# A change to a kernel

A Trainium2 kernel in Tile. Each change is traced through the code before it is run; then its result is given, and at the end why.

## The inputs

From the reference program:

~~~python
kernel_name = 'mk_seq_preln_d2_jaxref_r8_4ccac1'
~~~

The reference program's inputs, by name, type and shape:

~~~text
L0_attn_x: float32 [4, 1024, 128]
L0_attn_cpe1_w: float32 [128, 1, 3]
L0_attn_cpe1_b: float32 [128]
L0_attn_norm1_g: float32 [128]
L0_attn_norm1_b: float32 [128]
L0_attn_in_w: float32 [128, 128]
L0_attn_in_b: float32 [128]
L0_attn_actp_w: float32 [128, 128]
L0_attn_actp_b: float32 [128]
L0_attn_dwc_w: float32 [128, 1, 3]
L0_attn_dwc_b: float32 [128]
L0_attn_qk_w: float32 [128, 256]
L0_attn_qk_b: float32 [256]
L0_attn_lepe_w: float32 [128, 1, 3]
L0_attn_lepe_b: float32 [128]
L0_attn_out_w: float32 [128, 128]
L0_attn_out_b: float32 [128]
L0_attn_cpe2_w: float32 [128, 1, 3]
L0_attn_cpe2_b: float32 [128]
L0_attn_norm2_g: float32 [128]
L0_attn_norm2_b: float32 [128]
L0_attn_fc1_w: float32 [128, 512]
L0_attn_fc1_b: float32 [512]
L0_attn_fc2_w: float32 [512, 128]
L0_attn_fc2_b: float32 [128]
L0_ffn_centroids: float32 [64, 128]
L0_ffn_expert_biases: float32 [64]
L0_ffn_Ws_up: float32 [128, 64]
L0_ffn_Ws_down: float32 [64, 128]
L0_ffn_W_up: float32 [64, 128, 64]
L0_ffn_W_down: float32 [64, 64, 128]
L1_attn_Wq: float32 [128, 128]
L1_attn_Wk: float32 [128, 128]
L1_attn_Wv: float32 [128, 128]
L1_attn_Wo: float32 [128, 128]
L1_attn_bo: float32 [128]
L1_ffn_centroids: float32 [8, 128]
L1_ffn_ln_g: float32 [128]
L1_ffn_ln_b: float32 [128]
L1_ffn_w1: float32 [8, 128, 512]
L1_ffn_b1: float32 [8, 512]
L1_ffn_w2: float32 [8, 512, 128]
L1_ffn_b2: float32 [8, 128]
~~~

## The kernel

This version passes the check below. Parts that the changes do not touch are left out, as marked.

~~~python
from contextlib import ExitStack
import numpy as np
import ml_dtypes
import concourse.bacc as _bacc
import concourse.bass as bass
import concourse.tile as _tile
from concourse import mybir
from concourse.bass_utils import run_bass_kernel_spmd as _run
F32 = mybir.dt.float32
BF = mybir.dt.bfloat16
U32 = mybir.dt.uint32
AF = mybir.ActivationFunctionType
ALU = mybir.AluOpType
AX = mybir.AxisListType
PSUM = bass.MemoryType.PSUM
B, N, C, H, HD = 4, 1024, 128, 16, 8
T = B * N
NT = N // 128
EPS = 1e-5
NEG = -1e30
ECOLS = 8192
POLY = (-0.037, 0.481, -2.3, 4.917, -1.791)
VEC = ["cpe1_0", "cpe1_1", "cpe1_2", "cpe1_b", "dwc_0", "dwc_1", "dwc_2", "dwc_b",
# ... lines 24 to 26 left out
VI = {k: i for i, k in enumerate(VEC)}
WM = {}
# ... lines 29 to 33 left out
WMN = _o
ROWS = ["k_b", "fc2_b", "bo"] + [f"b2_{e}" for e in range(8)]
class Alloc:
    def __init__(self, pool):
        self.pool = pool
        self.n = 0
    def __call__(self, shape, dt=F32, tag=None, bufs=None):
        self.n += 1
        kw = {} if bufs is None else {"bufs": bufs}
        return self.pool.tile(list(shape), dt, tag=tag or f"u{self.n}", name=f"{tag or 'u'}_{self.n}", **kw)
class K:
    def __init__(self, tc, a, ctx):
        self.tc, self.a, self.nc = tc, a, tc.nc
        self.sb = Alloc(ctx.enter_context(tc.tile_pool(name="sb", bufs=1)))
        self.ps = Alloc(ctx.enter_context(tc.tile_pool(name="ps", bufs=1, space=PSUM)))
        self.dr = Alloc(ctx.enter_context(tc.tile_pool(name="dr", bufs=1, space=bass.MemoryType.DRAM)))
    def consts(self):
        nc, sb, a = self.nc, self.sb, self.a
        self.xv = a["x"].rearrange("(t p) c -> p t c", p=128)
        self.X = {}
# ... lines 54 to 57 left out
        self.rows = sb([128, 3 * C], F32, tag="rows")
        D = nc.sync.dma_start
        D(out=self.ident, in_=a["ident"])
        D(out=self.vec, in_=a["vec"])
        nq = WM["Wq"][0]
        D(out=self.wm[:, :nq], in_=a["wm"][:, :nq])
        D(out=self.rows, in_=a["rows"][0:3].rearrange("r c -> (r c)").partition_broadcast(128))
        self.rope = sb([128, 2, 128], F32, tag="rope")
        D(out=self.rope, in_=a["rope"])
        self.hm = sb([128, 128 + 16], F32, tag="hm")
        D(out=self.hm, in_=a["hm"])
        D(out=self.wm[:, nq:], in_=a["wm"][:, nq:])
        self.identb = sb([128, 128], BF, tag="identb")
        D(out=self.identb, in_=a["identb"])
        self.masks = sb([128, 2, 128], BF, tag="masks")
        D(out=self.masks, in_=a["masks"])
        self.eb = sb([128, 64], F32, tag="eb")
        D(out=self.eb, in_=a["eb"].partition_broadcast(128))
        self.wsd = sb([64, 128], F32, tag="wsd")
        D(out=self.wsd, in_=a["wsd"])
# ... lines 78 to 92 left out
    def att_consts(self):
        nc = self.nc
        one = self.E[0:3, :N // 2].bitcast(BF)
        nc.gpsimd.memset(one, 1.0)
        for t in self.va:
            nc.gpsimd.memset(t[:, :, :, 8:9], 1.0)
        for t in self.qst + self.q2st:
            nc.gpsimd.memset(t, 0.0)
        for r in range(2):
            nc.gpsimd.memset(self.kst[r * 64 + 32:r * 64 + 64], 0.0)
            nc.sync.dma_start(out=self.kst[r * 64 + 48:r * 64 + 51], in_=one.unsqueeze(1).broadcast_to([3, 8, N]))
    def load_x(self, b):
        self.X[b] = self.sb([128, NT, C], F32, tag="X", bufs=3)
        self.nc.sync.dma_start(out=self.X[b], in_=self.xv[:, b * NT:(b + 1) * NT])
    def v(self, name):
        return self.vec[:, VI[name]:VI[name] + 1]
    def w(self, name, lo=0, n=None):
        o, m = WM[name]
        return self.wm[:, o + lo:o + lo + (n or m)]
    def row(self, name):
        i = ROWS.index(name)
        return self.rows[:, i * C:(i + 1) * C]
    def ln_stats(self, src, n, tag):
        nc = self.nc
        st = self.sb([128, n, 6], F32, tag=tag + "st", bufs=2)
        mv = self.sb([128, n, 2], F32, tag=tag + "mv", bufs=2)
        for i in range(n):
            nc.vector.bn_stats(st[:, i], src[i])
            nc.vector.bn_aggr(mv[:, i], st[:, i])
        rs = self.sb([128, n], F32, tag=tag + "rs", bufs=2)
        nc.gpsimd.tensor_scalar(rs, mv[:, :, 1], EPS, None, op0=ALU.add)
        nc.gpsimd.tensor_tensor(rs, rs, self.mhalf[:, :n], op=ALU.pow)
        return mv, rs
    def norm_T(self, src, n, tag, evac):
        nc = self.nc
        mv, rs = self.ln_stats(src, n, tag)
        for i0 in range(0, n, 4):
            p = self.ps([128, 512], F32, tag="mm", bufs=2)
            for i in range(i0, i0 + 4):
                y = self.sb([128, 128], F32, tag="lny", bufs=3)
                nc.vector.tensor_scalar(y, src[i], mv[:, i, 0:1], rs[:, i:i + 1], op0=ALU.subtract, op1=ALU.mult)
                nc.tensor.transpose(p[:, (i - i0) * 128:(i - i0 + 1) * 128], y, self.ident)
            evac(p, i0)
    def conv(self, out, src, name, scale=None, bias=None, lo=0, n=N):
        nc = self.nc
        o = out[:, lo:lo + n]
        s1 = scale if scale is not None else self.v(name + "_1")
        if bias is None:
            nc.vector.tensor_scalar(o, src[:, 1 + lo:1 + lo + n], s1, None, op0=ALU.mult)
        else:
            nc.vector.tensor_scalar(o, src[:, 1 + lo:1 + lo + n], s1, bias, op0=ALU.mult, op1=ALU.add)
        nc.vector.scalar_tensor_tensor(o, src[:, lo:lo + n], self.v(name + "_0"), o, op0=ALU.mult, op1=ALU.add)
        nc.vector.scalar_tensor_tensor(o, src[:, 2 + lo:2 + lo + n], self.v(name + "_2"), o, op0=ALU.mult, op1=ALU.add)
    def padded(self, tag):
        t = self.sb([128, N + 2], F32, tag=tag)
        self.nc.gpsimd.memset(t[:, 0:1], 0.0)
        self.nc.gpsimd.memset(t[:, N + 1:N + 2], 0.0)
        return t
    SETS = {"A": "natural_log_exp_and_others", "B": "exp_and_others", "G": "gelu_and_others", "T": "gelu_apprx_tanh_and_others"}
    def after(self, later, earlier):
        self.tc.add_manual_dep(later, earlier.name, mybir.DependencyInfo(mybir.DependencyClass.NoSync, mybir.DependencyReason.DATA),
                               reason="activation table order")
    def table(self, t):
        if self.tab == t:
            return
        p = self.nc.scalar.preload_act_table_set(self.SETS[t]).ins
        for i in self.bound + (self.exps_open if t in "GT" else []):
            self.after(p, i)
        if t in "GT":
            self.exps_open = []
        if self.pre is not None:
            self.after(p, self.pre)
        self.bound = []
        if self.tab in (None, "G"):
            self.pre_e = p
        self.tab, self.pre = t, p
    def act(self, kind, *args, **kw):
        i = self.nc.scalar.activation(*args, **kw).ins
        if kind == "E":
            assert self.tab in ("A", "B")
            self.exps_open.append(i)
            self.after(i, self.pre_e)
        else:
            assert self.tab == kind, (self.tab, kind)
            self.bound.append(i)
            self.after(i, self.pre)
    def mm(self, shape=(128, 512), dt=F32):
        return self.ps(list(shape), dt, tag="mm", bufs=2)
    def silu(self, out, u, u_sc, bias, t):
        nc = self.nc
        self.act('B', t, u, AF.Tanh, bias=u_sc, scale=0.5)
        nc.vector.tensor_scalar(out, u, bias, 0.5, op0=ALU.add, op1=ALU.mult)
        nc.vector.scalar_tensor_tensor(out, t, 1.0, out, op0=ALU.add, op1=ALU.mult)
    def mlla(self, b):
        nc, sb = self.nc, self.sb
        mm = self.mm
        V = nc.vector
        halves = ((0, 512), (512, 512))
        yield "A", 1
        X = self.X[b]
# ... lines 193 to 197 left out
        x1 = sb([128, N], F32, tag="x1")
# ... lines 199 to 212 left out
        for lo, n in halves:
# ... lines 214 to 217 left out
        for lo, n in halves:
# ... lines 219 to 221 left out
            t = sb([128, 512], F32, tag="el", bufs=2)
# ... lines 223 to 227 left out
        for lo, n in halves:
            yield "B", 1
            t = sb([128, 512], F32, tag="el", bufs=2)
# ... lines 231 to 250 left out
            e = sb([128, 512], F32, tag="el", bufs=2)
# ... lines 252 to 271 left out
        for lo, n in halves:
# ... lines 273 to 275 left out
            e = sb([128, 512], F32, tag="el", bufs=2)
# ... lines 277 to 291 left out
        at = sb([128, N], F32, tag="vt")
        for h, (lo, n) in enumerate(halves):
# ... lines 294 to 307 left out
        for lo, n in halves:
# ... lines 309 to 313 left out
        x3 = sb([128, N], F32, tag="x1")
# ... lines 315 to 329 left out
        for h, (lo, n) in enumerate(halves):
# ... lines 331 to 344 left out
    def router(self, b, c):
        nc, sb = self.nc, self.sb
        V = nc.vector
        yield "A", 1
        X = self.X[b]
# ... lines 350 to 360 left out
        V.tensor_tensor(bi, ap, self.eb.unsqueeze(1).broadcast_to([128, 4, 64]), op=ALU.add)
        self.act('E', sg, ap, AF.Exp, scale=-1.0)
        V.tensor_scalar(sg, sg, 1.0, None, op0=ALU.add)
# ... lines 364 to 368 left out
        V.tensor_tensor(rp, rp, bi, op=ALU.not_equal)
        V.tensor_tensor(sg, sg, rp, op=ALU.mult)
        sm = sb([128, 4], F32, tag="r_sm")
        V.tensor_reduce(sm, sg, axis=AX.X, op=ALU.add)
        V.tensor_scalar(sm, sm, 1e-8, None, op0=ALU.add)
        V.reciprocal(sm, sm)
        V.scalar_tensor_tensor(sg, sg, 0.5, sm.unsqueeze(2).broadcast_to([128, 4, 64]), op0=ALU.mult, op1=ALU.mult)
        yield "A", 1
        tp = self.mm((64, 512))
        for i in range(4):
            nc.tensor.transpose(tp[:, i * 128:(i + 1) * 128], sg[:, i], self.ident)
        cw = sb([64, 512], F32, tag="el", bufs=2)
# ... lines 381 to 383 left out
    def experts(self, b, c):
        nc, sb, ps = self.nc, self.sb, self.ps
        cwd = self.cwd[c]
        wr = hd = None
        for p in range(33):
            yield "B", 2
            if p == 0:
                xf = self.xf[c]
                acc = ps([128, 512], F32, tag="acc")
                if b == 0:
                    E = self.E
# ... lines 395 to 401 left out
                    cwr = [sb([128, N], F32, tag=t) for t in ("x1", "act", "kt")]
# ... lines 403 to 416 left out
            t = sb([128, 512], F32, tag="el", bufs=2) if b else sb([128, 1024], F32, tag="L", bufs=2)[:, :512]
# ... lines 418 to 427 left out
        y = sb([128, 512], F32, tag="el", bufs=2)
# ... lines 429 to 434 left out
    def moe(self, b):
        self.xf = {}
        yield from self.router(b, 0)
        yield from self.router(b, 1)
        yield from self.experts(b, 0)
        yield from self.experts(b, 1)
        self.ready = b
    def side(self):
        for b in range(1, B):
            yield from self.moe(b)
            if b + 1 < B:
                self.load_x(b + 1)
                yield from self.mlla(b + 1)
    def parts(self, x, key, lo, n):
        nc, sb = self.nc, self.sb
        G = nc.gpsimd
# ... lines 451 to 458 left out
        for c, pt, m in runs:
            src = p[:, :m, :n] if pt is None else p[:, pt:pt + 1, :n].broadcast_to([128, m, n])
            nc.sync.dma_start(out=o[:, c:c + m], in_=src)
    def stack(self, dst, key, lo, n):
        v = self.scr[key].rearrange("(t r d) c n -> r (d c) t n", t=8, r=2)
        for r in range(2):
            d = dst[r * 64:r * 64 + 48]
            self.nc.sync.dma_start(out=d if key == "k" else d[:, :, r], in_=v[r, :, :, lo:lo + n])
    def att_proj(self, b):
        nc, sb = self.nc, self.sb
        X = self.X[b]
        self.qf = sb([128, N], F32, tag="qf")
        for h in range(2):
            lo = h * 512
            xa = sb([128, 512], F32, tag="xa", bufs=2)
            self.norm_T([X[:, h * 4 + i] for i in range(4)], 4, "ln", lambda p, i0: nc.scalar.copy(xa, p))
            p = self.mm()
            nc.tensor.matmul(p, lhsT=self.w("Wk"), rhs=xa, start=True, stop=True)
            kf = sb([128, 512], F32, tag="kf")
            nc.scalar.mul(kf, p, float(1.0 / np.sqrt(HD)))
            self.parts(kf, "k", lo, 512)
            p = self.mm()
            nc.tensor.matmul(p, lhsT=self.w("Wq"), rhs=xa, start=True, stop=True)
            nc.scalar.copy(self.qf[:, lo:lo + 512], p)
            self.parts(self.qf[:, lo:lo + 512], "q", lo, 512)
            p = self.mm((128, 4, H, 8))
            for i in range(4):
                nc.tensor.matmul(p[:, i].rearrange("p h d -> p (h d)"), lhsT=xa[:, i * 128:(i + 1) * 128],
                                 rhs=self.w("Wv"), start=True, stop=True)
            nc.vector.tensor_copy(self.va[b % 2][:, h * 4:h * 4 + 4, :, 0:8], p)
    def fill(self, ib, hp, off):
        nc, ps = self.nc, self.ps
        n = 128 * (ib + 1)
        qs = self.qst[ib // 2 % 2]
        qsl = slice(ib % 2 * 128, ib % 2 * 128 + 128)
        if n <= 512:
            t = ps([128, 2, 512], F32, tag="big", bufs=2)
            S = [t[:, 0, :n], t[:, 1, :n]]
        else:
            S = [ps([128, 1024], F32, tag="big", bufs=2)[:, :n] for _ in range(2)]
# ... lines 499 to 506 left out
        for r in range(2):
            h = 2 * hp + r
            nc.vector.tensor_scalar(self.E[:, off + r * n:off + (r + 1) * n], S[r], 1.0, None, op0=ALU.mult, op1=ALU.max,
                                    accum_out=st["m"][:, h:h + 1])
        nc.gpsimd.tensor_scalar(st["nm"][:, 2 * hp:2 * hp + 2], st["m"][:, 2 * hp:2 * hp + 2], -1.0, 0.0, op0=ALU.mult, op1=ALU.add)
    def exps(self, ib, hp, off):
        n = 128 * (ib + 1)
        st = self.st[ib]
        for r in range(2):
            h = 2 * hp + r
            e = self.E[:, off + r * n:off + (r + 1) * n]
            self.act('E', e, e, AF.Exp, bias=st["nm"][:, h:h + 1], accum_out=st["Z"][:, h:h + 1])
        self.nc.gpsimd.tensor_scalar(st["Zs"][:, 2 * hp:2 * hp + 2], st["Z"][:, 2 * hp:2 * hp + 2], 1e-9, 0.0, op0=ALU.mult, op1=ALU.add)
    def lns(self, ib, hp, off):
        n = 128 * (ib + 1)
        st = self.st[ib]
        for r in range(2):
            h = 2 * hp + r
            e = self.E[:, off + r * n:off + (r + 1) * n]
            L = self.sb([128, 1024], F32, tag="L", bufs=2)[:, :n]
            self.act('A', L, e, AF.Ln, bias=st["Zs"][:, h:h + 1])
            self.nc.vector.tensor_tensor_reduce(L, e, L, 1.0, 0.0, op0=ALU.mult, op1=ALU.add, accum_out=st["A"][:, h:h + 1])
    def stats(self, ib):
        self.st[ib] = {k: self.sb([128, H], F32, tag="st" + k, bufs=3) for k in ("m", "nm", "Z", "Zs", "A")}
    def entropy(self, ib):
        nc, sb = self.nc, self.sb
        st = self.st[ib]
        V, G = nc.vector, nc.gpsimd
        isl = slice(ib * 128, ib * 128 + 128)
        rz, Hh, pl, be = (sb([128, H], F32, tag=f"s{i}", bufs=2) for i in range(4))
        V.reciprocal(rz, st["Z"])
        self.act('A', Hh, st["Z"], AF.Ln)
        V.tensor_tensor(rz, st["A"], rz, op=ALU.mult)
        V.tensor_tensor(Hh, Hh, rz, op=ALU.subtract)
        V.tensor_scalar(pl, Hh, POLY[0], POLY[1], op0=ALU.mult, op1=ALU.add)
        V.tensor_tensor(pl, pl, Hh, op=ALU.mult)
        V.scalar_tensor_tensor(pl, pl, POLY[2], Hh, op0=ALU.add, op1=ALU.mult)
        V.scalar_tensor_tensor(pl, pl, POLY[3], Hh, op0=ALU.add, op1=ALU.mult)
        V.tensor_scalar(be, Hh, 0.5, None, op0=ALU.is_gt)
        V.scalar_tensor_tensor(pl, pl, POLY[4], be, op0=ALU.add, op1=ALU.mult)
        V.tensor_scalar(be, pl, 1.0, None, op0=ALU.max)
        bmb = sb([128, 2, 3, 8], BF, tag="s5", bufs=2)
        r0 = sb([128, 2, 8], F32, tag="s6", bufs=2)
        G.tensor_tensor(r0, be.rearrange("p (t r) -> p r t", r=2), st["nm"].rearrange("p (t r) -> p r t", r=2), op=ALU.mult)
        G.tensor_copy(bmb[:, :, 0], r0)
        G.tensor_tensor(r0, r0, bmb[:, :, 0], op=ALU.subtract)
        G.tensor_copy(bmb[:, :, 1], r0)
        G.tensor_tensor(bmb[:, :, 2], r0, bmb[:, :, 1], op=ALU.subtract)
        pb = self.big()
        tp = pb[:48, 512:576].bitcast(BF)
        nc.tensor.transpose(tp, bmb.rearrange("p r a t -> p (r a t)"), self.identb)
        ts = sb([48, 128], BF, tag="s7", bufs=2)
        V.tensor_copy(ts, tp)
        nc.sync.dma_start(out=self.bms.rearrange("r a t n -> (r a t) n")[:, isl], in_=ts)
        bb = sb([128, H, 8], F32, tag="s8")
        G.tensor_copy(bb, be.unsqueeze(2).broadcast_to([128, H, 8]))
        bp = pb[:, :128]
        nc.tensor.transpose(bp, bb.rearrange("p h d -> p (h d)"), self.ident)
        q2 = sb([128, 128], F32, tag="s8")
        V.tensor_tensor(q2, self.qf[:, isl], bp, op=ALU.mult)
        self.parts(q2, "Q", ib * 128, 128)
        if ib % 2 == 0:
            qt = ib // 2
            d = self.q2st[qt % 2]
            self.stack(d, "Q", qt * 256, 256)
            for r in range(2):
                nc.sync.dma_start(out=d[r * 64 + 48:r * 64 + 51, :, r], in_=self.bms[r, :, :, qt * 256:qt * 256 + 256])
    def p2(self, b, qt, g, jb):
        nc, sb, ps = self.nc, self.sb, self.ps
        nj = 2 * qt + 2
        if jb == 0:
            if g == 0:
                self.ots = sb([128, 4, 256], F32, tag="ots")
            self.ot = ps([128, 256], F32, tag="ot")
            nc.tensor.matmul(self.ot, lhsT=self.masks[0:1, 1, :], rhs=self.masks[0:1].rearrange("p a n -> p (a n)"), start=True, stop=False)
        ot = self.ot
        i0 = max(0, 128 * jb - 256 * qt)
        diag = jb >= 2 * qt
        q2 = self.q2st[qt % 2]
        S = ps([128, 2, 2, 256], F32, tag="big", bufs=2)
# ... lines 587 to 591 left out
        if diag:
            for r in range(2):
                nc.tensor.matmul(S[:, r, :, i0:i0 + 128], lhsT=self.identb,
                                 rhs=self.masks[:, 1:2].broadcast_to([128, 2, 128]), start=False, stop=True)
        pt = sb([128, 1024], F32, tag="PT", bufs=2).rearrange("p (r k n) -> p r k n", r=2, k=2)
        self.act('E', pt[:, :, :, i0:], S[:, :, :, i0:], AF.Exp)
        for k in range(2):
            for r in range(2):
                hq = 2 * k + r
                nc.tensor.matmul(ot[hq * 32:hq * 32 + 9, i0:], lhsT=self.va[b % 2][:, jb, 4 * g + hq],
                                 rhs=pt[:, r, k, i0:], start=False, stop=(jb == nj - 1))
        if jb == nj - 1:
            nc.vector.tensor_copy(self.ots[:, g], ot)
            if g == 3:
                self.p2_out(b, qt)
    def big(self):
        return self.ps([128, 1024], F32, tag="big", bufs=2)
    def p2_out(self, b, qt):
        nc, sb = self.nc, self.sb
        tm = self.big().rearrange("p (i g h d) -> p i g h d", i=2, g=4, h=4)
        for i in range(2):
            for g in range(4):
                nc.tensor.transpose(tm[:, i, g].rearrange("p h d -> p (h d)"), self.ots[:, g, i * 128:i * 128 + 128], self.ident)
        rz = sb([128, 2, 16, 1], F32, tag="rz")
        tv = tm.rearrange("p i g h d -> p i (g h) d")
        nc.vector.reciprocal(rz, tv[:, :, :, 8:9])
        on = sb([128, 2, 16, 8], F32, tag="on")
        nc.vector.tensor_tensor(on, tv[:, :, :, 0:8], rz.broadcast_to([128, 2, 16, 8]), op=ALU.mult)
        p = self.big()
        for i in range(2):
            nc.tensor.transpose(p[:, i * 128:i * 128 + 128], on[:, i].rearrange("p h d -> p (h d)"), self.ident)
        onT = sb([128, 256], F32, tag="on")
        nc.scalar.copy(onT, p[:, :256])
        p = self.big()
        for i in range(2):
            nc.tensor.matmul(p[:, i * 128:i * 128 + 128], lhsT=onT[:, i * 128:i * 128 + 128], rhs=self.w("Wo"), start=True, stop=True)
        xs = self.X[b][:, qt * 2:qt * 2 + 2]
        nc.vector.tensor_tensor(xs, xs, p[:, :256].rearrange("p (i c) -> p i c", i=2), op=ALU.add)
    def dump(self, b):
        self.nc.sync.dma_start(out=self.a["out"].rearrange("(t p) c -> p t c", p=128)[:, b * NT:(b + 1) * NT], in_=self.X[b])
    def tail_setup(self):
        self.base = self.dr([T, 2 * C], F32, tag="base")
        self.sc = self.sb([128, 8, T // 128], F32, tag="sc")
    def tail_consts(self):
        nc, sb = self.nc, self.sb
        D = nc.sync.dma_start
        self.tri = sb([128, 128], BF, tag="r1s")
        D(out=self.tri, in_=self.a["tri"])
        self.oneb = sb([128, 128], BF, tag="z")
        nc.gpsimd.memset(self.oneb, 1.0)
        self.b2r = sb([128, 8, C], F32, tag="kt")
        D(out=self.b2r, in_=self.a["rows"][3:11].partition_broadcast(128))
        self.cst = sb([128, 6, 15], F32, tag="hm")
        D(out=self.cst, in_=self.a["cst"].rearrange("a b -> (a b)").partition_broadcast(128).rearrange("p (a b) -> p a b", a=6))
        self.iob = sb([128, 128 + 4], BF, tag="rope")
        D(out=self.iob, in_=self.a["iob"].partition_broadcast(128))
        self.tp = sb([128, 32, 2], BF, tag="rows")
        D(out=self.tp, in_=self.a["tp"])
    def tail_pre(self, b):
        nc, sb = self.nc, self.sb
        X = self.X[b]
        for h in range(2):
            t0 = b * NT + h * 4
            bt = sb([128, 4, 256], F32, tag="L", bufs=2)
            mv, rs = self.ln_stats([X[:, h * 4 + i] for i in range(4)], 4, "ln")
            for i in range(4):
                nc.vector.tensor_scalar(bt[:, i, :128], X[:, h * 4 + i], mv[:, i, 0:1], rs[:, i:i + 1], op0=ALU.subtract, op1=ALU.mult)
            mv, rs = self.ln_stats([bt[:, i, :128] for i in range(4)], 4, "ln")
            p = self.big()
            for i in range(4):
                n0 = bt[:, i, 128:]
                nc.vector.tensor_scalar(n0, bt[:, i, :128], mv[:, i, 0:1], rs[:, i:i + 1], op0=ALU.subtract, op1=ALU.mult)
                nc.tensor.transpose(p[:, i * 128:(i + 1) * 128], n0, self.ident)
            nc.gpsimd.tensor_tensor(bt[:, :, :128], bt[:, :, :128], X[:, h * 4:h * 4 + 4], op=ALU.add)
            nc.sync.dma_start(out=self.base.rearrange("(t p) c -> p t c", p=128)[:, t0:t0 + 4], in_=bt)
            nT = sb([128, 512], F32, tag="xa", bufs=2)
            nc.vector.tensor_scalar(nT, p[:, :512], self.v("lng"), self.v("lnb"), op0=ALU.mult, op1=ALU.add)
            s = p[:, 512:544].rearrange("p (t e) -> p t e", t=4)
            for i in range(4):
                nc.tensor.matmul(s[:, i], lhsT=nT[:, i * 128:(i + 1) * 128], rhs=self.w("cent2"), start=True, stop=True)
            nc.vector.tensor_copy(self.sc[:, :, t0:t0 + 4], s.rearrange("p t e -> p e t"))
    def tail(self):
        nc, sb, ps = self.nc, self.sb, self.ps
        V = nc.vector
        nt = T // 128
        self.tail_consts()
        sc = self.sc
        mm2 = sb([128, 16], F32, tag="t_mm")
        V.tensor_reduce(mm2[:, :8], sc, axis=AX.X, op=ALU.max)
        V.tensor_reduce(mm2[:, 8:], sc, axis=AX.X, op=ALU.min)
        V.tensor_scalar(mm2[:, 8:], mm2[:, 8:], -1.0, None, op0=ALU.mult)
        p = ps([16, 128], F32, tag="mm", bufs=2)
        nc.tensor.transpose(p, mm2, self.ident)
        m1 = sb([16, 1], F32, tag="t_m1")
        V.tensor_reduce(m1, p, axis=AX.X, op=ALU.max)
        dg = sb([16, 16 + 128], F32, tag="t_dg")
        V.tensor_scalar(dg[:, :16], self.ident[:16, :16], m1, None, op0=ALU.mult)
        V.memset(dg[:, 16:], 1.0)
        p = ps([128, 16], F32, tag="mm", bufs=2)
        nc.tensor.matmul(p, lhsT=dg[:, 16:], rhs=dg[:, :16], start=True, stop=True)
        V.tensor_copy(mm2, p)
        rg = sb([128, 8], F32, tag="t_rg")
        V.tensor_tensor(rg, mm2[:, :8], mm2[:, 8:], op=ALU.add)
        V.tensor_scalar(rg, rg, 1e-30, None, op0=ALU.max)
        V.reciprocal(rg, rg)
        V.tensor_scalar(rg, rg, float(2 ** 24 - 128), None, op0=ALU.mult)
        V.tensor_tensor(sc, sc, mm2[:, 8:].unsqueeze(2).broadcast_to([128, 8, nt]), op=ALU.add)
        V.tensor_tensor(sc, sc, rg.unsqueeze(2).broadcast_to([128, 8, nt]), op=ALU.mult)
        ki = sb([128, 8, nt], mybir.dt.int32, tag="on")
        V.tensor_scalar(ki, sc, 32.0, None, op0=ALU.add)
        V.tensor_copy(sc, ki)
        tk = sb([128, nt], F32, tag="t_tk")
        V.memset(tk, 0.0)
        yield
        for e in range(8):
            sel = sb([128, nt], BF, tag="t_sel", bufs=2)
            if e < 7:
                ke = sb([128, nt], F32, tag="t_ke", bufs=2)
                V.scalar_tensor_tensor(ke, tk, -float(2 ** 26), sc[:, e], op0=ALU.mult, op1=ALU.add)
                b = sb([128, 1], F32, tag="t_b", bufs=2)
                V.memset(b, 0.0)
                for j in range(6):
                    step = float(16 ** (5 - j))
                    cm = sb([128, 2048], BF, tag="PT", bufs=2)[:, :15 * nt].rearrange("p (a t) -> p a t", a=15)
                    V.scalar_tensor_tensor(cm, ke.unsqueeze(1).broadcast_to([128, 15, nt]), b,
                                           self.cst[:, j].unsqueeze(2).broadcast_to([128, 15, nt]), op0=ALU.subtract, op1=ALU.is_ge)
                    cn = sb([128, 15], BF, tag="t_cn", bufs=2)
                    with nc.allow_low_precision("counts up to 32"):
                        V.tensor_reduce(cn, cm, axis=AX.X, op=ALU.add)
                    p = ps([128, 15], F32, tag="mm", bufs=2)
                    nc.tensor.matmul(p, lhsT=self.oneb, rhs=cn, start=True, stop=True)
                    m = sb([128, 16], F32, tag="t_m", bufs=2)
                    V.tensor_scalar(m[:, :15], p, 512.0, 0.0, op0=ALU.is_ge, op1=ALU.add, accum_out=m[:, 15:16])
                    b2 = sb([128, 1], F32, tag="t_b", bufs=2)
                    V.scalar_tensor_tensor(b2, m[:, 15:16], step, b, op0=ALU.mult, op1=ALU.add)
                    b = b2
                    yield
                gt = sb([128, nt], BF, tag="t_gt", bufs=2)
                eq = sb([128, nt], BF, tag="t_eq", bufs=2)
                cg = sb([128, 1], F32, tag="t_cg", bufs=2)
                V.tensor_scalar(eq, ke, b, None, op0=ALU.is_equal)
                V.tensor_scalar(gt, ke, b, 0.0, op0=ALU.is_gt, op1=ALU.add, accum_out=cg)
                ex = sb([128, nt], F32, tag="t_ex", bufs=2)
                exb = sb([128, nt], BF, tag="t_exb", bufs=2)
                V.tensor_tensor_scan(ex, eq, eq, 0.0, op0=ALU.add, op1=ALU.bypass)
                V.scalar_tensor_tensor(exb, ex, cg, eq, op0=ALU.add, op1=ALU.subtract)
                p = ps([128, nt], F32, tag="mm", bufs=2)
                nc.tensor.matmul(p, lhsT=self.tri, rhs=eq, start=True, stop=False)
                nc.tensor.matmul(p, lhsT=self.oneb, rhs=exb, start=False, stop=True)
                V.scalar_tensor_tensor(eq, p, 512.0, eq, op0=ALU.is_lt, op1=ALU.mult)
                V.tensor_tensor(sel, eq, gt, op=ALU.add)
                V.tensor_tensor(tk, tk, sel, op=ALU.add)
            else:
                V.tensor_scalar(sel, tk, -1.0, 1.0, op0=ALU.mult, op1=ALU.add)
            yield
            ex = sb([128, nt], F32, tag="t_ex", bufs=2)
            exb = sb([128, nt], BF, tag="t_exb", bufs=2)
            V.tensor_tensor_scan(ex, sel, sel, 0.0, op0=ALU.add, op1=ALU.bypass)
            V.tensor_tensor(exb, ex, sel, op=ALU.subtract)
            p = ps([128, nt], F32, tag="mm", bufs=2)
            nc.tensor.matmul(p, lhsT=self.tri, rhs=sel, start=True, stop=False)
            nc.tensor.matmul(p, lhsT=self.oneb, rhs=exb, start=False, stop=True)
            pos = sb([128, nt], F32, tag="t_pos", bufs=2)
            r = sb([128, nt], F32, tag="t_r", bufs=2)
            q = sb([128, nt], F32, tag="t_q", bufs=2)
            V.tensor_copy(pos, p)
            V.tensor_scalar(r, pos, 128.0, None, op0=ALU.is_ge)
            V.scalar_tensor_tensor(r, pos, 256.0, r, op0=ALU.is_ge, op1=ALU.add)
            V.scalar_tensor_tensor(r, pos, 384.0, r, op0=ALU.is_ge, op1=ALU.add)
            V.scalar_tensor_tensor(q, r, -128.0, pos, op0=ALU.mult, op1=ALU.add)
            rh = sb([128, nt, 4], BF, tag="t_rh", bufs=2)
            V.tensor_tensor(rh, r.unsqueeze(2).broadcast_to([128, nt, 4]), self.iob[:, 128:].unsqueeze(1).broadcast_to([128, nt, 4]), op=ALU.is_equal)
            V.tensor_tensor(rh, rh, sel.unsqueeze(2).broadcast_to([128, nt, 4]), op=ALU.mult)
            vv = sb([128, nt, 2, 4], BF, tag="t_vv", bufs=2)
            for i in range(2):
                V.tensor_tensor(vv[:, :, i], rh, self.tp[:, :, i].unsqueeze(2).broadcast_to([128, nt, 4]), op=ALU.mult)
            p = ps([128, 8], F32, tag="mm", bufs=2)
            for t in range(nt):
                oh = sb([128, 128], BF, tag="lny", bufs=3)
                V.tensor_scalar(oh, self.iob[:, :128], q[:, t:t + 1], None, op0=ALU.is_equal)
                nc.tensor.matmul(p, lhsT=oh, rhs=vv[:, t].rearrange("p a b -> p (a b)"), start=(t == 0), stop=(t == nt - 1))
            lo = sb([128, 4], F32, tag="t_lo", bufs=2)
            V.tensor_copy(lo, p[:, 4:8])
            ix = sb([128, 4], U32, tag="t_ix", bufs=2)
            V.scalar_tensor_tensor(ix, p[:, 0:4], 128.0, lo, op0=ALU.mult, op1=ALU.add)
            yield
            wt = sb([128, N + 2], F32, tag=("padA", "padB")[e % 2])
            w1, w2 = wt[:, :512], wt[:, 512:1024]
            nc.sync.dma_start(out=w1, in_=self.a["w1"][e])
            nc.sync.dma_start(out=w2, in_=self.a["w2"][e])
            g = sb([128, 4, 2 * C], F32, tag="x1")
            for i in range(4):
                nc.gpsimd.indirect_dma_start(out=g[:, i], out_offset=None, in_=self.base,
                                             in_offset=bass.IndirectOffsetOnAxis(ap=ix[:, i:i + 1], axis=0))
            p = ps([128, 512], F32, tag="mm", bufs=2)
            for i in range(4):
                nc.tensor.transpose(p[:, i * 128:(i + 1) * 128], g[:, i, C:], self.ident)
            nT = sb([128, 512], F32, tag="tm", bufs=2)
            V.tensor_scalar(nT, p, self.v("lng"), self.v("lnb"), op0=ALU.mult, op1=ALU.add)
            V.tensor_tensor(g[:, :, :C], g[:, :, :C], self.b2r[:, e].unsqueeze(1).broadcast_to([128, 4, C]), op=ALU.add)
            hd = sb([128, 4, 512], F32, tag="hd")
            for c in range(4):
                p = ps([128, 512], F32, tag="mm", bufs=2)
                nc.tensor.matmul(p, lhsT=w1[:, c * 128:(c + 1) * 128], rhs=nT, start=True, stop=True)
                self.act('T', hd[:, c], p, AF.Gelu_apprx_tanh, bias=self.v(f"b1_{e * 4 + c}"))
                yield
            p = ps([128, 4, 128], F32, tag="mm", bufs=2)
            for i in range(4):
                for c in range(4):
                    nc.tensor.matmul(p[:, i], lhsT=hd[:, c, i * 128:(i + 1) * 128], rhs=w2[:, c * 128:(c + 1) * 128],
                                     start=(c == 0), stop=(c == 3))
            o = sb([128, 4, C], F32, tag="act")
            V.tensor_tensor(o, g[:, :, :C], p, op=ALU.add)
            for i in range(4):
                nc.gpsimd.indirect_dma_start(out=self.a["out"], out_offset=bass.IndirectOffsetOnAxis(ap=ix[:, i:i + 1], axis=0),
                                             in_=o[:, i], in_offset=None)
            yield
class Side:
    def __init__(self, gen):
        self.g = gen
        self.next = next(gen, None)
        self.done = 0.0
    def step(self):
        c = self.next[1]
        self.next = next(self.g, None)
        self.done += c
        return c
    @property
    def kind(self):
        return self.next[0] if self.next else None
SIDE_TOTAL = (206.0, 206.0, 150.0, 0.0)
def build(tc, a, upto=4):
    with ExitStack() as ctx:
# ... lines 825 to 833 left out
        while pro.kind:
            table("G" if pro.kind == "G" else "B")
            pro.step()
        k.load_x(1)
        s0, s1 = Side(k.moe(0)), Side(k.mlla(1))
        while s0.kind or s1.kind:
            p = s1 if s1.kind and (not s0.kind or s1.done * 2.2 < s0.done - 6) else s0
            table("G" if p.kind == "G" else "B")
            p.step()
        k.att_consts()
        if upto == 4:
            k.tail_setup()
        side = Side(k.side())
        def side_run(budget, kinds="AB"):
            while budget > 0 and side.kind and side.kind in kinds:
                if side.kind in "BG":
                    table(side.kind)
                budget -= side.step()
            return budget
        def drain(b):
            while k.ready < b and side.kind:
                if side.kind in "BG" or k.tab == "G":
                    table("G" if side.kind == "G" else "B")
                side.step()
        p2q, fresh = [], []
        k.st = {}
        first = True
        for b in range(B):
            drain(b)
            side.done = 0.0
            k.att_proj(b)
            k.stack(k.qst[(NT // 2 - 1) % 2], "q", N - 256, 256)
            for u in p2q + fresh:
                k.p2(*u)
            p2q, fresh = [], []
            k.stack(k.kst, "k", 0, N)
            for i in range(NT):
                nc.gpsimd.tensor_tensor(k.X[b][:, i], k.X[b][:, i], k.row("bo"), op=ALU.add)
            chunks, cur, off = [], [], 0
            for ib in range(NT - 1, -1, -1):
# ... lines 874 to 882 left out
            for ci, ch in enumerate(chunks):
# ... lines 884 to 890 left out
                S = max(len(take), 12)
# ... lines 892 to 895 left out
                for s in range(S):
                    f = (s + 1) / S
                    while fi < len(ch) and fi < len(ch) * min(1.0, 1.25 * f + 0.1):
                        ib, hp, off = ch[fi]
                        if ib // 2 == loaded and ib % 2 and hp == 0 and loaded:
                            loaded -= 1
                            k.stack(k.qst[loaded % 2], "q", loaded * 256, 256)
                        if hp == 0:
                            k.stats(ib)
# ... lines 905 to 932 left out
            if upto == 3 and b:
                k.dump(b - 1)
        for u in p2q + fresh:
            k.p2(*u)
        if upto == 3:
            k.dump(B - 1)
            return
        k.tail_pre(B - 1)
        table("T")
        for _ in k.tail():
            pass
def pack(d):
    f = np.float32
    g = lambda n: np.asarray(d[n])
    m = lambda n: g("L0_attn_" + n)
    o = {}
    o["x"] = g("L0_attn_x").reshape(T, C)
    cols = {}
    for nm in ("cpe1", "dwc", "lepe", "cpe2"):
        for t in range(3):
            cols[f"{nm}_{t}"] = m(nm + "_w")[:, 0, t]
        cols[nm + "_b"] = m(nm + "_b")
    cols.update(n1g=m("norm1_g"), n1b=m("norm1_b"), n2g=m("norm2_g"), n2b=m("norm2_b"), in_b=m("in_b"), actp_b=m("actp_b"),
                q_b=m("qk_b")[:C], out_b=m("out_b"))
    cols.update(lng=g("L1_ffn_ln_g"), lnb=g("L1_ffn_ln_b"))
    for e in range(8):
        for c in range(4):
            cols[f"b1_{e * 4 + c}"] = g("L1_ffn_b1")[e, c * 128:(c + 1) * 128]
    for c in range(4):
        cols[f"fc1_b{c}"] = m("fc1_b")[c * 128:(c + 1) * 128]
    o["vec"] = np.stack([cols[k] for k in VEC], axis=1)
    ws = dict(actp=m("actp_w"), q=m("qk_w")[:, :C], k=m("qk_w")[:, C:], out=m("out_w"), fc1=m("fc1_w"),
              fc2=m("fc2_w").reshape(4, 128, C).transpose(1, 0, 2).reshape(128, 512),
              Wq=g("L1_attn_Wq").T, Wk=g("L1_attn_Wk").T, Wv=g("L1_attn_Wv").T, Wo=g("L1_attn_Wo").T,
              cent=g("L0_ffn_centroids").T, Wsu=g("L0_ffn_Ws_up"), cent2=g("L1_ffn_centroids").T)
    ws["in"] = m("in_w")
    o["wm"] = np.concatenate([ws[k] for k in WM], axis=1)
    o["rows"] = np.concatenate([np.stack([m("qk_b")[C:], m("fc2_b"), g("L1_attn_bo")]), g("L1_ffn_b2")])
    o["ident"] = np.eye(128, dtype=f)
    o["identb"] = np.eye(128, dtype=ml_dtypes.bfloat16)
    i = np.arange(128)
    mk = np.zeros((128, 2, 128), f)
    mk[:, 0] = np.where(i[None, :] > i[:, None], NEG, 0)
    mk[:, 1] = np.where(i[:, None] > i[None, :], NEG, 0)
    o["masks"] = mk.astype(ml_dtypes.bfloat16)
    sel = np.zeros((3, 32, 16, 2, 64), f)
    for p in range(16):
        for e in range(2):
            sel[:, 2 * p + e, p, e] = 1
    o["sel"] = sel.reshape(96, 2048).astype(ml_dtypes.bfloat16)
    th = f(1.0) / np.power(f(10000.0), np.arange(64, dtype=f) / f(64)).astype(f)
    R = np.zeros((128, 128), f)
    for k in range(64):
        c, s = np.cos(th[k]), np.sin(th[k])
        R[2 * k, 2 * k], R[2 * k, 2 * k + 1], R[2 * k + 1, 2 * k], R[2 * k + 1, 2 * k + 1] = c, -s, s, c
    o["rope"] = np.stack([R.T, R], axis=1)
    hh = i // HD
    o["hm"] = np.concatenate([(hh[:, None] == hh[None, :]), (hh[:, None] == np.arange(16)[None, :])], axis=1).astype(f)
    o["eb"] = g("L0_ffn_expert_biases")
    up = g("L0_ffn_W_up").reshape(32, 2, C, 64).transpose(0, 2, 1, 3).reshape(32, C, 128)
    o["wpair"] = np.concatenate([up, g("L0_ffn_W_down").reshape(32, 128, C)], axis=2).reshape(16, 2, 128, 256).transpose(0, 2, 1, 3)
    o["w1"] = g("L1_ffn_w1")
    o["w2"] = g("L1_ffn_w2").reshape(8, 4, 128, C).transpose(0, 2, 1, 3).reshape(8, 128, 512)
    bf = ml_dtypes.bfloat16
    o["tri"] = (i[:, None] < i[None, :]).astype(bf)
    o["cst"] = np.array([[c * 16 ** (5 - j) for c in range(1, 16)] for j in range(6)], f)
    o["iob"] = np.concatenate([i, np.arange(4)]).astype(bf)
    o["tp"] = np.stack([np.broadcast_to(np.arange(32), (128, 32)), np.broadcast_to(i[:, None], (128, 32))], axis=2).astype(bf)
    o["wsd"] = g("L0_ffn_Ws_down")
    return {k: np.ascontiguousarray(v) for k, v in o.items()}
def kernel(**inputs):
    ins = pack(inputs)
    nc = _bacc.Bacc("TRN2", target_bir_lowering=False, num_devices=1)
    a = {k: nc.dram_tensor(k, v.shape, mybir.dt.from_np(v.dtype), kind="ExternalInput").ap() for k, v in ins.items()}
    out = nc.dram_tensor("out_0_dram", (T, C), F32, kind="ExternalOutput")
    a["out"] = out.ap()
    with _tile.TileContext(nc, schedule_with_timeline_sim=True) as tc:
        build(tc, a)
    r = _run(nc, [ins], core_ids=[0])
    return r.results[0]["out_0_dram"].reshape(B, N, C)
~~~

## The check

Each version is built for the chip and then run in the instruction-level simulator with its race detector on. The run must end, and the outputs must be finite and agree with the reference within bounds. A version can fail by a data race, a semaphore race, a deadlock, NaN or inf, wrong values, a read of memory that it has not written, or a refusal by the build. The simulator fills memory that was never written with NaN and refuses most reads of bytes that still belong to an earlier tile. Tile gives a tile its slot at its first write; tiles of one tag take their slots in the order in which the code first writes them, while other ready work may be reordered; a deadlock over slots is found when the kernel is built.

## Change 1, to the kernel above

~~~diff
--- before.py
+++ after.py
@@ -641,12 +641,18 @@
         nc.gpsimd.memset(self.oneb, 1.0)
         self.b2r = sb([128, 8, C], F32, tag="kt")
         D(out=self.b2r, in_=self.a["rows"][3:11].partition_broadcast(128))
-        self.cst = sb([128, 6, 15], F32, tag="hm")
-        D(out=self.cst, in_=self.a["cst"].rearrange("a b -> (a b)").partition_broadcast(128).rearrange("p (a b) -> p a b", a=6))
-        self.iob = sb([128, 128 + 4], BF, tag="rope")
-        D(out=self.iob, in_=self.a["iob"].partition_broadcast(128))
-        self.tp = sb([128, 32, 2], BF, tag="rows")
-        D(out=self.tp, in_=self.a["tp"])
+        t = sb([128, 256], F32, tag="rope")
+        self.cst, self.iq, self.ir, self.idx = t[:, :96].rearrange("p (a b) -> p a b", a=6), t[:, 96:128], t[:, 128:144], t[:, 144:176]
+        D(out=t[:, :176], in_=self.a["cst"])
+        self.selc = sb([128, 384], F32, tag="rows")[:32, :224]
+        D(out=self.selc, in_=self.a["selc"])
+        self.steps = sb([128, 144], F32, tag="hm")[:, :112].rearrange("p (a b) -> p a b", a=7)
+        for j in range(6):
+            nc.gpsimd.memset(self.steps[:, j, :15], float(16 ** (5 - j)))
+        nc.gpsimd.memset(self.steps[:, 0, 15:16], 0.0)
+        self.cn = [sb([128, 16], BF, tag=f"t_cn{i}") for i in range(2)]
+        for c in self.cn:
+            nc.gpsimd.memset(c, 4.0)
     def tail_pre(self, b):
         nc, sb = self.nc, self.sb
         X = self.X[b]
@@ -672,22 +678,23 @@
             nc.vector.tensor_copy(self.sc[:, :, t0:t0 + 4], s.rearrange("p t e -> p e t"))
     def tail(self):
         nc, sb, ps = self.nc, self.sb, self.ps
-        V = nc.vector
+        V, G = nc.vector, nc.gpsimd
         nt = T // 128
         self.tail_consts()
         sc = self.sc
+        acc = lambda r, n: ps([128, 512], F32, tag="acc")[:r, :n]
         mm2 = sb([128, 16], F32, tag="t_mm")
         V.tensor_reduce(mm2[:, :8], sc, axis=AX.X, op=ALU.max)
         V.tensor_reduce(mm2[:, 8:], sc, axis=AX.X, op=ALU.min)
         V.tensor_scalar(mm2[:, 8:], mm2[:, 8:], -1.0, None, op0=ALU.mult)
-        p = ps([16, 128], F32, tag="mm", bufs=2)
+        p = acc(16, 128)
         nc.tensor.transpose(p, mm2, self.ident)
         m1 = sb([16, 1], F32, tag="t_m1")
         V.tensor_reduce(m1, p, axis=AX.X, op=ALU.max)
-        dg = sb([16, 16 + 128], F32, tag="t_dg")
+        dg = sb([128, 256], F32, tag="on")[:16, :144]
         V.tensor_scalar(dg[:, :16], self.ident[:16, :16], m1, None, op0=ALU.mult)
         V.memset(dg[:, 16:], 1.0)
-        p = ps([128, 16], F32, tag="mm", bufs=2)
+        p = acc(128, 16)
         nc.tensor.matmul(p, lhsT=dg[:, 16:], rhs=dg[:, :16], start=True, stop=True)
         V.tensor_copy(mm2, p)
         rg = sb([128, 8], F32, tag="t_rg")
@@ -702,30 +709,23 @@
         V.tensor_copy(sc, ki)
         tk = sb([128, nt], F32, tag="t_tk")
         V.memset(tk, 0.0)
-        yield
         for e in range(8):
             sel = sb([128, nt], BF, tag="t_sel", bufs=2)
             if e < 7:
                 ke = sb([128, nt], F32, tag="t_ke", bufs=2)
                 V.scalar_tensor_tensor(ke, tk, -float(2 ** 26), sc[:, e], op0=ALU.mult, op1=ALU.add)
-                b = sb([128, 1], F32, tag="t_b", bufs=2)
-                V.memset(b, 0.0)
                 for j in range(6):
-                    step = float(16 ** (5 - j))
                     cm = sb([128, 2048], BF, tag="PT", bufs=2)[:, :15 * nt].rearrange("p (a t) -> p a t", a=15)
-                    V.scalar_tensor_tensor(cm, ke.unsqueeze(1).broadcast_to([128, 15, nt]), b,
-                                           self.cst[:, j].unsqueeze(2).broadcast_to([128, 15, nt]), op0=ALU.subtract, op1=ALU.is_ge)
-                    cn = sb([128, 15], BF, tag="t_cn", bufs=2)
+                    V.scalar_tensor_tensor(cm, ke.unsqueeze(1).broadcast_to([128, 15, nt]), self.steps[:, j, 15:16],
+                                           self.cst[:, j, :15].unsqueeze(2).broadcast_to([128, 15, nt]), op0=ALU.subtract, op1=ALU.is_ge)
+                    cn = self.cn[j % 2]
                     with nc.allow_low_precision("counts up to 32"):
-                        V.tensor_reduce(cn, cm, axis=AX.X, op=ALU.add)
-                    p = ps([128, 15], F32, tag="mm", bufs=2)
+                        V.tensor_reduce(cn[:, :15], cm, axis=AX.X, op=ALU.add)
+                    p = acc(128, 16)
                     nc.tensor.matmul(p, lhsT=self.oneb, rhs=cn, start=True, stop=True)
                     m = sb([128, 16], F32, tag="t_m", bufs=2)
-                    V.tensor_scalar(m[:, :15], p, 512.0, 0.0, op0=ALU.is_ge, op1=ALU.add, accum_out=m[:, 15:16])
-                    b2 = sb([128, 1], F32, tag="t_b", bufs=2)
-                    V.scalar_tensor_tensor(b2, m[:, 15:16], step, b, op0=ALU.mult, op1=ALU.add)
-                    b = b2
-                    yield
+                    V.scalar_tensor_tensor(m, p, 512.0, self.steps[:, j], op0=ALU.is_ge, op1=ALU.mult, accum_out=self.steps[:, j + 1, 15:16])
+                b = self.steps[:, 6, 15:16]
                 gt = sb([128, nt], BF, tag="t_gt", bufs=2)
                 eq = sb([128, nt], BF, tag="t_eq", bufs=2)
                 cg = sb([128, 1], F32, tag="t_cg", bufs=2)
@@ -735,7 +735,7 @@
                 exb = sb([128, nt], BF, tag="t_exb", bufs=2)
                 V.tensor_tensor_scan(ex, eq, eq, 0.0, op0=ALU.add, op1=ALU.bypass)
                 V.scalar_tensor_tensor(exb, ex, cg, eq, op0=ALU.add, op1=ALU.subtract)
-                p = ps([128, nt], F32, tag="mm", bufs=2)
+                p = acc(128, nt)
                 nc.tensor.matmul(p, lhsT=self.tri, rhs=eq, start=True, stop=False)
                 nc.tensor.matmul(p, lhsT=self.oneb, rhs=exb, start=False, stop=True)
                 V.scalar_tensor_tensor(eq, p, 512.0, eq, op0=ALU.is_lt, op1=ALU.mult)
@@ -743,69 +743,64 @@
                 V.tensor_tensor(tk, tk, sel, op=ALU.add)
             else:
                 V.tensor_scalar(sel, tk, -1.0, 1.0, op0=ALU.mult, op1=ALU.add)
-            yield
             ex = sb([128, nt], F32, tag="t_ex", bufs=2)
             exb = sb([128, nt], BF, tag="t_exb", bufs=2)
             V.tensor_tensor_scan(ex, sel, sel, 0.0, op0=ALU.add, op1=ALU.bypass)
             V.tensor_tensor(exb, ex, sel, op=ALU.subtract)
-            p = ps([128, nt], F32, tag="mm", bufs=2)
+            p = ps([128, 256], F32, tag="ot")[:, :nt]
             nc.tensor.matmul(p, lhsT=self.tri, rhs=sel, start=True, stop=False)
             nc.tensor.matmul(p, lhsT=self.oneb, rhs=exb, start=False, stop=True)
             pos = sb([128, nt], F32, tag="t_pos", bufs=2)
             r = sb([128, nt], F32, tag="t_r", bufs=2)
             q = sb([128, nt], F32, tag="t_q", bufs=2)
-            V.tensor_copy(pos, p)
-            V.tensor_scalar(r, pos, 128.0, None, op0=ALU.is_ge)
-            V.scalar_tensor_tensor(r, pos, 256.0, r, op0=ALU.is_ge, op1=ALU.add)
-            V.scalar_tensor_tensor(r, pos, 384.0, r, op0=ALU.is_ge, op1=ALU.add)
-            V.scalar_tensor_tensor(q, r, -128.0, pos, op0=ALU.mult, op1=ALU.add)
-            rh = sb([128, nt, 4], BF, tag="t_rh", bufs=2)
-            V.tensor_tensor(rh, r.unsqueeze(2).broadcast_to([128, nt, 4]), self.iob[:, 128:].unsqueeze(1).broadcast_to([128, nt, 4]), op=ALU.is_equal)
-            V.tensor_tensor(rh, rh, sel.unsqueeze(2).broadcast_to([128, nt, 4]), op=ALU.mult)
-            vv = sb([128, nt, 2, 4], BF, tag="t_vv", bufs=2)
-            for i in range(2):
-                V.tensor_tensor(vv[:, :, i], rh, self.tp[:, :, i].unsqueeze(2).broadcast_to([128, nt, 4]), op=ALU.mult)
-            p = ps([128, 8], F32, tag="mm", bufs=2)
+            V.scalar_tensor_tensor(pos, sel, -1024.0, p, op0=ALU.mult, op1=ALU.add)
+            V.tensor_scalar(r, pos, 1.0 / 32, 31.515625, op0=ALU.mult, op1=ALU.add)
+            V.tensor_scalar(r, r, float(3 * 2 ** 22), float(3 * 2 ** 22), op0=ALU.add, op1=ALU.subtract)
+            V.scalar_tensor_tensor(q, r, -32.0, pos, op0=ALU.mult, op1=ALU.add)
+            oh = sb([128, 1024], F32, tag="L", bufs=2).rearrange("p (t q) -> p t q", t=nt)
+            rh = sb([128, 512], F32, tag="xa", bufs=2).rearrange("p (t r) -> p t r", t=nt)
+            V.tensor_tensor(rh, r.unsqueeze(2).broadcast_to([128, nt, 16]), self.ir.unsqueeze(1).broadcast_to([128, nt, 16]), op=ALU.is_equal)
+            V.tensor_tensor(oh, q.unsqueeze(2).broadcast_to([128, nt, 32]), self.iq.unsqueeze(1).broadcast_to([128, nt, 32]), op=ALU.is_equal)
+            G.tensor_tensor(rh, rh, self.idx.unsqueeze(2).broadcast_to([128, nt, 16]), op=ALU.mult)
+            p = ps([128, 256], F32, tag="ot")
             for t in range(nt):
-                oh = sb([128, 128], BF, tag="lny", bufs=3)
-                V.tensor_scalar(oh, self.iob[:, :128], q[:, t:t + 1], None, op0=ALU.is_equal)
-                nc.tensor.matmul(p, lhsT=oh, rhs=vv[:, t].rearrange("p a b -> p (a b)"), start=(t == 0), stop=(t == nt - 1))
-            lo = sb([128, 4], F32, tag="t_lo", bufs=2)
-            V.tensor_copy(lo, p[:, 4:8])
+                nc.tensor.matmul(p[:32, :16], lhsT=oh[:, t], rhs=rh[:, t], start=(t == 0), stop=(t == nt - 1))
+            ls = sb([128, 128], F32, tag="s8")[:32, :16]
+            nc.scalar.copy(ls, p[:32, :16])
+            p = ps([128, 256], F32, tag="ot")
+            for c in range(4):
+                nc.tensor.matmul(p[:, :4], lhsT=self.selc[:, 96 - 32 * c:224 - 32 * c], rhs=ls[:, 4 * c:4 * c + 4], start=(c == 0), stop=(c == 3))
             ix = sb([128, 4], U32, tag="t_ix", bufs=2)
-            V.scalar_tensor_tensor(ix, p[:, 0:4], 128.0, lo, op0=ALU.mult, op1=ALU.add)
-            yield
+            V.tensor_copy(ix, p[:, :4])
             wt = sb([128, N + 2], F32, tag=("padA", "padB")[e % 2])
             w1, w2 = wt[:, :512], wt[:, 512:1024]
             nc.sync.dma_start(out=w1, in_=self.a["w1"][e])
             nc.sync.dma_start(out=w2, in_=self.a["w2"][e])
-            g = sb([128, 4, 2 * C], F32, tag="x1")
-            for i in range(4):
-                nc.gpsimd.indirect_dma_start(out=g[:, i], out_offset=None, in_=self.base,
-                                             in_offset=bass.IndirectOffsetOnAxis(ap=ix[:, i:i + 1], axis=0))
-            p = ps([128, 512], F32, tag="mm", bufs=2)
+            g = sb([128, 4, 2 * C], F32, tag=("x1", "act")[e % 2])
+            for i in range(4):
+                G.indirect_dma_start(out=g[:, i], out_offset=None, in_=self.base,
+                                     in_offset=bass.IndirectOffsetOnAxis(ap=ix[:, i:i + 1], axis=0))
+            p = self.big()
             for i in range(4):
                 nc.tensor.transpose(p[:, i * 128:(i + 1) * 128], g[:, i, C:], self.ident)
             nT = sb([128, 512], F32, tag="tm", bufs=2)
-            V.tensor_scalar(nT, p, self.v("lng"), self.v("lnb"), op0=ALU.mult, op1=ALU.add)
-            V.tensor_tensor(g[:, :, :C], g[:, :, :C], self.b2r[:, e].unsqueeze(1).broadcast_to([128, 4, C]), op=ALU.add)
+            nc.scalar.activation(nT, p[:, :512], AF.Identity, bias=self.v("lnb"), scale=self.v("lng"))
+            G.tensor_tensor(g[:, :, :C], g[:, :, :C], self.b2r[:, e].unsqueeze(1).broadcast_to([128, 4, C]), op=ALU.add)
             hd = sb([128, 4, 512], F32, tag="hd")
             for c in range(4):
-                p = ps([128, 512], F32, tag="mm", bufs=2)
+                p = self.mm()
                 nc.tensor.matmul(p, lhsT=w1[:, c * 128:(c + 1) * 128], rhs=nT, start=True, stop=True)
                 self.act('T', hd[:, c], p, AF.Gelu_apprx_tanh, bias=self.v(f"b1_{e * 4 + c}"))
-                yield
-            p = ps([128, 4, 128], F32, tag="mm", bufs=2)
+            p = self.big()[:, :512].rearrange("p (i c) -> p i c", i=4)
             for i in range(4):
                 for c in range(4):
                     nc.tensor.matmul(p[:, i], lhsT=hd[:, c, i * 128:(i + 1) * 128], rhs=w2[:, c * 128:(c + 1) * 128],
                                      start=(c == 0), stop=(c == 3))
-            o = sb([128, 4, C], F32, tag="act")
+            o = sb([128, 4, C], F32, tag="el", bufs=2)
             V.tensor_tensor(o, g[:, :, :C], p, op=ALU.add)
             for i in range(4):
-                nc.gpsimd.indirect_dma_start(out=self.a["out"], out_offset=bass.IndirectOffsetOnAxis(ap=ix[:, i:i + 1], axis=0),
-                                             in_=o[:, i], in_offset=None)
-            yield
+                G.indirect_dma_start(out=self.a["out"], out_offset=bass.IndirectOffsetOnAxis(ap=ix[:, i:i + 1], axis=0),
+                                     in_=o[:, i], in_offset=None)
 class Side:
     def __init__(self, gen):
         self.g = gen
@@ -939,8 +934,7 @@
             return
         k.tail_pre(B - 1)
         table("T")
-        for _ in k.tail():
-            pass
+        k.tail()
 def pack(d):
     f = np.float32
     g = lambda n: np.asarray(d[n])
@@ -975,11 +969,6 @@
     mk[:, 0] = np.where(i[None, :] > i[:, None], NEG, 0)
     mk[:, 1] = np.where(i[:, None] > i[None, :], NEG, 0)
     o["masks"] = mk.astype(ml_dtypes.bfloat16)
-    sel = np.zeros((3, 32, 16, 2, 64), f)
-    for p in range(16):
-        for e in range(2):
-            sel[:, 2 * p + e, p, e] = 1
-    o["sel"] = sel.reshape(96, 2048).astype(ml_dtypes.bfloat16)
     th = f(1.0) / np.power(f(10000.0), np.arange(64, dtype=f) / f(64)).astype(f)
     R = np.zeros((128, 128), f)
     for k in range(64):
@@ -995,9 +984,10 @@
     o["w2"] = g("L1_ffn_w2").reshape(8, 4, 128, C).transpose(0, 2, 1, 3).reshape(8, 128, 512)
     bf = ml_dtypes.bfloat16
     o["tri"] = (i[:, None] < i[None, :]).astype(bf)
-    o["cst"] = np.array([[c * 16 ** (5 - j) for c in range(1, 16)] for j in range(6)], f)
-    o["iob"] = np.concatenate([i, np.arange(4)]).astype(bf)
-    o["tp"] = np.stack([np.broadcast_to(np.arange(32), (128, 32)), np.broadcast_to(i[:, None], (128, 32))], axis=2).astype(bf)
+    cst = np.array([[c * 16 ** (5 - j) for c in range(1, 17)] for j in range(6)], f).reshape(-1)
+    cst = np.broadcast_to(np.concatenate([cst, np.arange(32) - 1024.0, np.arange(16)]), (128, 144))
+    o["cst"] = np.concatenate([cst, 128 * np.arange(32)[None, :] + i[:, None]], axis=1).astype(f)
+    o["selc"] = np.eye(32, 224, 96, dtype=f)
     o["wsd"] = g("L0_ffn_Ws_down")
     return {k: np.ascontiguousarray(v) for k, v in o.items()}
 def kernel(**inputs):
~~~

### Trace

1. The hunks, in order.
- `tail_consts`: `cst`, `iq`, `ir`, `idx` become views of one F32 tile on tag "rope"; `selc` takes "rows", `steps` takes "hm"; two BF tiles `cn` are set to 4.0.
- Head of `tail`: `acc` hands out slices of PSUM tag "acc"; `dg` moves to tag "on".
- Radix search: the threshold lives in `steps[:, j, 15]`; one instruction replaces two; yields go.
- Tie break: PSUM from "acc".
- Index build: PSUM tag "ot", new `pos`, `r`, `q`; `oh` on "L", `rh` on "xa", `ls` on "s8"; four `selc` matmuls. Expert part: `g` alternates "x1"/"act", `big()` tiles, `nT` on ScalarE, bias add on GpSimd, `o` on "el".
- `build`: `k.tail()` is a plain call.
- `pack`: `sel`, `iob`, `tp` go; new `cst`, `selc`.

2. Constants. `cst` is 96 + 32 + 16 + 32 = 176 columns, matching `D(out=t[:, :176], ...)`. `t[:, 96:128]` holds 0..31 minus 1024, `t[:, 128:144]` holds 0..15, `t[:, 144:176]` holds 128t + p. Tag sizes match the old users: "rope" 256, "rows" 384, "hm" 144 floats; 7 x 16 = 112 fits. `selc` is [32, 224] on both sides. Is `a["sel"]` still read? No printed line reads it; parts of `consts`, `router` and `experts` are left out.

3. Who writes `steps` before each read? The memsets cover rows 0..5, columns 0..14, and `steps[:, 0, 15:16]`. Trip j=0 reads `steps[:, 0, 15:16]` and the whole row `steps[:, 0]`, all written, and writes `steps[:, 1, 15:16]` through `accum_out`. Trip j=3 reads row 3, whose column 15 came from trip 2. Trip j=5 writes `steps[:, 6, 15]`, the only part of row 6 that is read. The input row j and the accumulator in row j+1 are disjoint. `steps[:, 0, 15]` is never rewritten, so each expert restarts from 0.

4. Value of the fused step. `cn[:, 15]` stays 4.0 because the reduce writes `cn[:, :15]`. The ones matmul gives 128 x 4 = 512 in column 15, so `is_ge` 512 yields 1 and `m[:, 15]` = b_j. Columns 0..14 give the step or 0. The sum is count x step + b_j, the old `b2`. All values are integers below 2^24, so fp32 is exact. The Trainium skill, "VectorE: DVE Perf Modes", describes an op that writes its accumulator as a main instruction plus an accumulator read; which reduction the builder attaches to `scalar_tensor_tensor` with `op1=ALU.mult` the Trainium skill does not say. With a sum the line is right, and the verdict does not rest on another reading. One input is in PSUM, one in SBUF, output fp32, all from partition 0.

5. Rounding of `r`. Selected tokens have pos = P - 1024, P in 0..511. Then pos/32 + 31.515625 = P/32 - 0.484375 = k + (m - 15.5)/32 for P = 32k + m. P=0 gives -0.484, P=31 gives +0.484, P=32 gives 0.516, P=511 gives 15.484. Adding 3 x 2^22 lands in [2^23, 2^24), spacing 1, so the fp32 result rounds to 0, 0, 1, 15 with no tie. q = pos - 32k = m - 1024 matches `iq[m]`. Unselected tokens have pos = P in 0..512: r = round(P/32 + 31.5156) is at least 32, outside `ir`, and q is about -1024..-993, so `oh` may fire. Does that pollute the product? `rh` is zero for such a token, so the term vanishes.

6. Index matmuls. `p[:32, :16]` accumulates over t=0..31 with `start=(t == 0)`: entry [m, k] is the token id 128t + p of the single token with P = 32k + m. Ids up to 4095 times 0/1 in fp32 are exact. `selc[i, j]` is 1 at j = i + 96. For c=0 the slice 96:224 has its 1 at column i; for c=1, slice 64:192, at i + 32; for c=3, slice 0:128, at i + 96. So `p[32c + i, n]` = `ls[i, 4c + n]`, and the other terms add zero. All 32 x 16 = 512 ids appear once in `ix`. The order differs from before, but gather and scatter use the same `ix[:, i:i + 1]`. Operands start at partition 0 with K=32, output fp32 PSUM, and the first matmul writes all 128 partitions with `start`.

7. Slots of "ot" and "acc", one buffer each. The first "ot" tile is read only by the `pos` line; the second by `nc.scalar.copy(ls, ...)`; the third reads `ls` and is read by `V.tensor_copy(ix, ...)`. Each reader depends on nothing from the successor. On "acc", each `p` is read once before the next is written. "acc" stays one bank; PSUM has mm 2 + big 4 + acc 1 + ot 1 = 8 banks, with no new tag.

8. Tag "on", one buffer. `dg` is last read by the broadcast matmul; `ki` is written after `rg`, which derives from that matmul. The release precedes the need. The older `onT` of `p2_out` ends before the tail.

9. Can the constant loads block a queue? `t`, `selc`, `steps` wait for the last readers of `rope`, `rows`, `hm`. The printed readers, such as `k.row("bo")`, are earlier in the code and need nothing from the tail; the passing code put tail constants on these same three tags, and the new writers include GpSimd memsets, which are issued only once the slot is allocated.

10. Expert part. e=0: `g` on "x1", `o` on "el"; e=1: `g` on "act", now [128, 1024] floats, the size of `sb([128, N], F32, tag=t)` in `experts`. `g` for e=2 waits for the `o` add of e=0, which needs `big()` slot two; slot one was freed by the `nT` activation. For e=1 the transposes take the first slot, the w2 matmuls the second after `o` of e=0. No cycle forms. The four groups `p[:, i]` share a bank but run one after another, each with its own `start`; the Trainium skill, "PSUM — Partial Sum Buffer", says `first_mm` clears bits and leaves data, so finished groups survive.

11. Engine legality. `G.tensor_tensor` on `rh` and `g` touches SBUF only. The `nT` activation reads PSUM with fp32 pointer scale and bias. It bypasses `self.act`; the Trainium skill, "ScalarE: Activation LUTs", lists identity and copy in every table set, so its order against `table("T")` is harmless. `g[:, :, :C]` and `g[:, i, C:]` are disjoint, and Tile orders the gathers before both.

12. Remaining places. `oh` (1024 floats) and `rh` (512) are written whole before the matmuls. No `yield` remains in `tail`, so `k.tail()` executes. New SBUF is two 32-byte tiles, while `t_dg`, `t_rh`, `t_vv` and others go. The removed yields carried no waits.

13. Weighing. No printed line leads to a fault. The riskiest new access is the `accum_out` write into `steps[:, j + 1, 15:16]` read on the next trip, closed by `memset(self.steps[:, 0, 15:16], 0.0)`, `memset(c, 4.0)` and the sum in step 4. Residual risks are a builder refusal or different reduction for that instruction, and an unseen reader of `a["sel"]`. The forecast is a pass.

Verdict before the run: it passes the check (chance of passing: 66 in 100).

### Result

The version passed the check.

## Why change 1 passed

A near version produced NaN or inf:

~~~text
output 0 (4, 1024, 128): relative error nan (under 2e-2 is asked for); farthest at (0, 1, 0): nan for 38.523502349853516; 8064 of 524288 elements are not finite
~~~

From that version to this one:

~~~diff
--- before.py
+++ after.py
@@ -756,5 +756,5 @@
             V.scalar_tensor_tensor(pos, sel, -1024.0, p, op0=ALU.mult, op1=ALU.add)
             V.tensor_scalar(r, pos, 1.0 / 32, 31.515625, op0=ALU.mult, op1=ALU.add)
-            V.tensor_scalar(r, r, float(2 ** 23), float(2 ** 23), op0=ALU.add, op1=ALU.subtract)
+            V.tensor_scalar(r, r, float(3 * 2 ** 22), float(3 * 2 ** 22), op0=ALU.add, op1=ALU.subtract)
             V.scalar_tensor_tensor(q, r, -32.0, pos, op0=ALU.mult, op1=ALU.add)
             oh = sb([128, 1024], F32, tag="L", bufs=2).rearrange("p (t q) -> p t q", t=nt)
~~~

The most fragile place is the rounding that turns a position P = 32k + m into `r` = k. The line before it leaves k + (m − 15.5)/32, which is negative for P = 0..15. The rule is fp32 spacing: 1 in [2^23, 2^24), 0.5 just below 2^23. It follows from the code's arithmetic and from fp32 compute, which the Trainium skill, "VectorE: DVE Perf Modes", states. `float(3 * 2 ** 22)` keeps every sum inside that range, so `r` is an integer.

With `float(2 ** 23)` a negative value falls below 2^23. Values under −0.25, P = 0..7, round to −0.5, which matches nothing in `self.ir`. Their `rh` rows are zero, eight entries of `ls` stay 0, and `ix` names row 0 there. Over 8 experts, 64 tokens lose their index. Token 0 is among them, since positions follow token order, but row 0 is still scattered to. That leaves 63 unwritten rows, and 63 × 128 = 8064, the count in the message. Token 1 has P of 0 or 1, which fits "(0, 1, 0)". The NaN is likely the simulator's fill for never-written output; the message does not name its source. On a chip: not run.

The trace in hindsight. Step 5 decided it: it ran P = 0, 31, 32 and 511 and placed the sum in the range of spacing 1. Step 13 named the `accum_out` write as the riskiest access, while the near version broke at the rounding constant. Step 2 rested on left-out lines for `a["sel"]`, step 9 for the readers of `rope` and `hm`, and step 4 on an assumed sum. The pass settles these for the build and the simulator: the instruction is accepted, it yields the old threshold, and the removed `sel` is not needed. The accumulator's behaviour on a chip is not run.

To carry over. Where a change rounds to an integer by adding and subtracting a large fp32 constant, compute the smallest and largest input and check that both sums stay where the spacing is 1; with 2^23 itself, a negative input can round to a half.
